# A change to a kernel

A Trainium2 kernel in raw Bass. Each change is traced through the code before it is run; then its result is given, and at the end why.

## The inputs

The reference program's inputs, by name, type and shape:

~~~text
x: float32 [128, 64, 128]
ctx_1024: float32 [128, 64, 128]
mask_BxSxS2_ik1: int32 [128, 64, 64]
L0_attn_Wqkv_w: float32 [384, 128]
L0_attn_Wqkv_b: float32 [384]
L0_attn_out_w: float32 [128, 128]
L0_attn_out_b: float32 [128]
L0_attn_distance_decay: float32 [1]
L0_xattn_Wq: float32 [128, 128]
L0_xattn_bq: float32 [128]
L0_xattn_Wk: float32 [32, 128]
L0_xattn_bk: float32 [32]
L0_xattn_Wv: float32 [32, 128]
L0_xattn_bv: float32 [32]
L0_xattn_Wo: float32 [128, 128]
L0_xattn_bo: float32 [128]
L0_xattn_ln_g: float32 [128]
L0_xattn_ln_b: float32 [128]
L0_ffn_router_w: float32 [8, 128]
L0_ffn_router_b: float32 [8]
L0_ffn_W: float32 [8, 128, 256]
L0_ffn_V: float32 [8, 128, 256]
L0_ffn_W_out: float32 [8, 256, 128]
L1_attn_Wq: float32 [128, 1024]
L1_attn_Wk: float32 [128, 1024]
L1_attn_Wv: float32 [128, 1024]
L1_attn_Wo: float32 [1024, 128]
L1_attn_bo: float32 [128]
L1_xattn_w_cq: float32 [128]
L1_xattn_b_cq: float32 []
L1_xattn_w_c: float32 [128]
L1_xattn_b_c: float32 []
L1_xattn_w_q: float32 [128]
L1_xattn_b_q: float32 []
L1_xattn_W_l: float32 [128, 512]
L1_xattn_b_l: float32 [128]
L1_ffn_wr: float32 [128, 8]
L1_ffn_br: float32 [8]
L1_ffn_w1: float32 [8, 128, 512]
L1_ffn_b1: float32 [8, 512]
L1_ffn_w2: float32 [8, 512, 128]
L1_ffn_b2: float32 [8, 128]
~~~

## The kernel

This version passes the check below. Parts that the changes do not touch are left out, as marked.

~~~python
from contextlib import ExitStack, contextmanager
import numpy as np
import concourse.bass as bass
from concourse import mybir
F32 = mybir.dt.float32
BF16 = mybir.dt.bfloat16
I32 = mybir.dt.int32
U32 = mybir.dt.uint32
ALU = mybir.AluOpType
ACT = mybir.ActivationFunctionType
AX = mybir.AxisListType
P = 128
# ... lines 13 to 20 left out
CAP = 256
# ... lines 22 to 51 left out
def late(t, n):
    return not isinstance(t, int) or t >= n
# ... lines 54 to 189 left out
def small_head_attentions(nc, k):
# ... lines 191 to 195 left out
    with ExitStack() as c:
        def sb(n, shape, dt=F32):
            return c.enter_context(nc.sbuf_tensor(f"sa_{n}", shape, dt))
        def ps(n, shape):
            return c.enter_context(nc.psum_tensor(f"sa_{n}", shape, F32))
# ... lines 201 to 229 left out
        ps_y = ps("ps_y", [P, 512])
# ... lines 231 to 233 left out
        ot_ps, y_ps, xt_ps = (ps_y[:, n * P:(n + 1) * P] for n in range(3))
# ... lines 235 to 299 left out
        def _(pool):
# ... lines 301 to 338 left out
            def step(i, u, cross):
                for stage, behind in ((split_heads, 3), (add_bias, 8), (subtract_max, 4)):
                    n = i - behind
                    if has(n, ITEMS):
                        over = is_cross(n, cross)
                        stage(n, n - NT if over else n, (u - behind) % SLOTS, over)
# ... lines 345 to 348 left out
        def _(pe):
            pe.wait_ge(setup, 2)
            def x_transpose(n, t, v, cross):
# ... lines 352 to 356 left out
                pe.transpose(xt_ps, xn[:, v % 2], k.ident[:]).then_inc(xt_made, 1)
# ... lines 358 to 403 left out
            def p_transpose(n, t, v, cross):
# ... lines 405 to 408 left out
                for m in range(PAIRS):
                    if m % 4 == 0 and has(n + 2, ITEMS):
                        pe.wait_ge(bank_taken, 2 * (n + 2) + 1 + m // 4)
                    mm = pe.transpose(pt_ps[:, m], flat[:, m], k.ident[:])
# ... lines 413 to 424 left out
            def o_transpose(n, t, v, cross):
# ... lines 426 to 430 left out
                pe.transpose(ot_ps, o_sb[:, v % 2].rearrange("p h d -> p (h d)"), k.ident[:]).then_inc(ot_made, 1)
# ... lines 432 to 437 left out
            def step(i, u, cross):
                for stage, behind in ((scores, 4), (project, 2), (o_transpose, 9), (x_transpose, 1), (p_transpose, 6),
                                      (out_project, 9), (project_v, 2), (values, 7)):
                    n = i - behind
                    if has(n, ITEMS):
                        over = is_cross(n, cross)
                        stage(n, n - NT if over else n, (u - behind) % SLOTS, over)
            items(pe, step, 8)
        @block.scalar
        def _(act):
# ... lines 448 to 486 left out
            def step(i, u, cross):
                for stage, behind in ((k_copy, 2), (o_copy, 9), (x_copy, 1), (normalise, 0), (p_copy, 6), (v_copy, 2),
                                      (exponential, 5)):
                    n = i - behind
                    if has(n, ITEMS):
                        over = is_cross(n, cross)
                        stage(n, n - NT if over else n, (u - behind) % SLOTS, over)
# ... lines 494 to 501 left out
        def _(dve):
# ... lines 503 to 573 left out
            def step(i, u, cross):
                for stage, behind in ((weigh, 4), (invert, 8), (q_copy, 2), (divide, 8), (maximum, 4), (residual, 9),
                                      (aggregate, 10), (sums, 9)):
                    n = i - behind
                    if has(n, ITEMS):
                        over = is_cross(n, cross)
                        stage(n, n - NT if over else n, (u - behind) % SLOTS, over)
# ... lines 581 to 586 left out
def project_and_score(nc, k):
    NT = k.tiles
    NG = NT // GROUP
    with ExitStack() as c:
        def sb(n, shape, dt=F32):
            return c.enter_context(nc.sbuf_tensor(f"xp_{n}", shape, dt))
        def banks(n):
            return [c.enter_context(nc.psum_tensor(f"xp_{n}{u}", [P, GROUP, P], F32)) for u in range(2)]
# ... lines 595 to 600 left out
        ps_t, ps_y, ps_x, ps_l = banks("t"), banks("y"), banks("x"), banks("l")
# ... lines 602 to 623 left out
        def _(pe):
            def o_transpose(g):
                if g >= 2:
                    pe.wait_ge(ot_ready, g - 1)
                for n in range(GROUP):
                    mm = pe.transpose(ps_t[g % 2][:, n], k.o_all[:, g * GROUP + n], k.ident[:])
                mm.then_inc(ot_made, 1)
            def project(g):
# ... lines 632 to 634 left out
                for n in range(GROUP):
                    mm = pe.matmul(ps_y[g % 2][:, n], ot[:, g % 2, n], k.x_wo_centred[:], start=True, stop=True)
                mm.then_inc(y_made, 1)
            def x_transpose(g):
# ... lines 639 to 641 left out
                for n in range(GROUP):
                    mm = pe.transpose(ps_x[g % 2][:, n], k.x_res[:, g * GROUP + n], k.ident[:])
# ... lines 644 to 662 left out
        def _(act):
# ... lines 664 to 668 left out
            def x_copy(g):
# ... lines 670 to 672 left out
                act.copy(xt[:, g % 2], ps_x[g % 2][:]).then_inc(xt_ready, 1)
# ... lines 674 to 684 left out
        def _(dve):
            def residual(g):
# ... lines 687 to 690 left out
                for n in range(GROUP):
                    t = g * GROUP + n
                    op = dve.scalar_tensor_tensor(out=k.x_res[:, t], in0=ps_y[g % 2][:, n], scalar=k.o_scale[:, t:t + 1],
# ... lines 694 to 752 left out
def chosen_slots(nc, k, name, top, slots, xn_dram=None):
    NT = k.tiles
    NS = slots
    with ExitStack() as c:
        def sb(n, shape, dt=F32):
            return c.enter_context(nc.sbuf_tensor(f"{name}_{n}", shape, dt))
# ... lines 759 to 796 left out
        ps_l = c.enter_context(nc.psum_tensor(f"{name}_l", [P, 512], F32))
# ... lines 798 to 955 left out
def two_expert_ffn(nc, k):
    NT = k.tiles
    with ExitStack() as c:
        def sb(n, shape, dt=F32):
            return c.enter_context(nc.sbuf_tensor(f"m0_{n}", shape, dt))
# ... lines 961 to 970 left out
        ps_t = c.enter_context(nc.psum_tensor("m0_t", [P, 512], F32))
        ps_h = [c.enter_context(nc.psum_tensor(f"m0_h{n}", [P, 2, 2, CAP], F32)) for n in range(2)]
        ps_y = c.enter_context(nc.psum_tensor("m0_y", [P, 512], F32))
# ... lines 974 to 976 left out
        hid_ready, y_made, y_ready = sem("hid_ready"), sem("y_made"), sem("y_ready")
# ... lines 978 to 1001 left out
        def _(pe):
            def transposes(e):
                if e:
                    pe.wait_ge(xt_ready, e)
                for half in range(HALVES):
                    pe.wait_ge(gathered[HALVES * e + half], 16)
                    mm = pe.transpose(ps_t[:, half * P:(half + 1) * P], xg[:, HALVES * e + half], k.ident[:])
                mm.then_inc(xt_made, 1)
            def hidden(e):
                pe.wait_ge(xt_ready, e + 1)
                if e >= 2:
                    pe.wait_ge(hid_ready, e - 1)
                for n, weight in ((1, k.f0_v), (0, k.f0_w)):
                    for f in range(2):
                        mm = pe.matmul(ps_h[e % 2][:, n, f], weight[:, e, f * P:(f + 1) * P], xgt[:, e % 2],
                                       start=True, stop=True)
                mm.then_inc(h_made, 1)
            def output(e):
                pe.wait_ge(hid_ready, e + 1)
                if e:
                    pe.wait_ge(y_ready, e)
                for half in range(HALVES):
                    for f in range(2):
                        mm = pe.matmul(ps_y[:, half * P:(half + 1) * P], hid[:, e % 2, f, half * P:(half + 1) * P],
# ... lines 1026 to 1035 left out
        def _(act):
            for i in range(NE + 2):
# ... lines 1038 to 1042 left out
                if 1 <= i <= NE:
                    e = i - 1
                    act.wait_ge(h_made, e + 1)
                    if e >= 2:
                        act.wait_ge(hid_ready, e - 1)
                    act.activation(gate[:, e % 2], ps_h[e % 2][:, 1], ACT.Silu).then_inc(gate_ready, 1)
                if i >= 2:
                    e = i - 2
                    act.wait_ge(y_made, e + 1)
                    act.copy(y[:, HALVES * e:HALVES * (e + 1)].rearrange("p n c -> p (n c)"), ps_y[:, 0:CAP])\
# ... lines 1053 to 1061 left out
        def _(dve):
            for e in range(NE):
# ... lines 1064 to 1066 left out
                dve.tensor_tensor(hid[:, e % 2], ps_h[e % 2][:, 0], gate[:, e % 2], ALU.mult).then_inc(hid_ready, 1)
# ... lines 1068 to 1088 left out
def wide_head_attention(nc, k):
# ... lines 1090 to 1093 left out
    with ExitStack() as c:
        def sb(n, shape, dt=F32):
            return c.enter_context(nc.sbuf_tensor(f"wa_{n}", shape, dt))
        def ps(n, shape):
            return c.enter_context(nc.psum_tensor(f"wa_{n}", shape, F32))
# ... lines 1099 to 1178 left out
        def _(pool):
# ... lines 1180 to 1207 left out
            def step(i, u):
                for stage, behind in ((rotate(1), 2), (divide, 4), (add_bias, 5), (rotate(0), 1), (subtract_max, 3),
# ... lines 1210 to 1213 left out
                    if has(i - behind, NT):
                        stage(i - behind, (u - behind) % 2)
# ... lines 1216 to 1222 left out
        def _(pe):
            def x_transpose(i, t, v):
# ... lines 1225 to 1227 left out
                pe.transpose(ps_o[:, 1, 0], xn[:, v % 2], k.ident[:]).then_inc(xt_made, 1)
# ... lines 1229 to 1266 left out
            def p_transpose(i, t, v):
# ... lines 1268 to 1271 left out
                for m in range(PAIRS):
                    mm = pe.transpose(pt_ps[:, m], flat[:, m], k.ident[:])
# ... lines 1274 to 1296 left out
            def step(i, u):
                for stage, behind in ((project(0), 1), (out_project, 5), (x_transpose, 0), (scores, 3), (project(1), 1),
                                      (p_transpose, 4), (project_v, 2), (values, 4)):
                    if has(i - behind, NT):
                        stage(i, i - behind, (u - behind) % 4)
            pipeline(pe, NT, step, LAST, 4, 8)
        @block.scalar
        def _(act):
# ... lines 1305 to 1341 left out
            def step(i, u):
# ... lines 1343 to 1350 left out
                for stage, behind in ((o_copy, 5), (v_copy, 3), (normalise, 0), (x_copy, 0), (p_copy, 4), (exponential, 3)):
# ... lines 1352 to 1358 left out
                    if has(i - behind, NT):
                        stage(i - behind, (u - behind) % 4)
            pipeline(act, NT, step, LAST, 4, 40)
        @block.vector
        def _(dve):
# ... lines 1364 to 1415 left out
            def step(i, u):
                def when(stage, behind):
                    if has(i - behind, NT):
                        stage(i - behind, (u - behind) % 2)
# ... lines 1420 to 1448 left out
def context_scores(nc, k):
    NT = k.tiles
    NG = NT // GROUP
    with ExitStack() as c:
        def sb(n, shape, dt=F32):
            return c.enter_context(nc.sbuf_tensor(f"cs_{n}", shape, dt))
        def banks(n):
            return [c.enter_context(nc.psum_tensor(f"cs_{n}{u}", [P, 512], F32)) for u in range(2)]
# ... lines 1457 to 1466 left out
        ps_x, ps_s, ps_a = banks("x"), banks("s"), banks("a")
# ... lines 1468 to 1503 left out
        def _(pe):
            def x_transpose(g):
# ... lines 1506 to 1508 left out
                for n in range(GROUP):
                    xn_of = k.xn_first[:, g, n] if g < k.first_groups else xn[:, g % 2, n]
                    mm = pe.transpose(ps_x[g % 2][:, n * P:(n + 1) * P], xn_of, k.ident[:])
# ... lines 1512 to 1522 left out
            def att_transpose(g):
# ... lines 1524 to 1526 left out
                for pair in range(GROUP // 2):
                    mm = pe.transpose(ps_a[g % 2][:, pair * P:(pair + 1) * P],
                                      att[:, g % 2, 2 * pair:2 * pair + 2].rearrange("p n s -> p (n s)"), k.ident[:])
# ... lines 1530 to 1547 left out
        def _(act):
# ... lines 1549 to 1560 left out
            def x_copy(g):
                act.wait_ge(xt_made, g + 1)
                act.copy(k.xt_all[:, rows(g)].rearrange("p n c -> p (n c)"), ps_x[g % 2][:]).then_inc(xt_ready, 1)
# ... lines 1564 to 1622 left out
def context_mix(nc, k):
    NT = k.tiles
    NG = NT // GROUP
    with ExitStack() as c:
        def sb(n, shape, dt=F32):
            return c.enter_context(nc.sbuf_tensor(f"cm_{n}", shape, dt))
        def pair_of_banks(n):
            return c.enter_context(nc.psum_tensor(f"cm_{n}", [P, 2, 512], F32))
# ... lines 1631 to 1717 left out
        def _(pe):
            def row_weights_in():
                pe.transpose(ps_w[0:NT, 0:P], k.row_max[:], k.ident[:]).then_inc(m_made, 1)
            def row_weights_out():
                pe.wait_ge(w_ready, 1)
                pe.transpose(ps_w[:, P:P + NT], tw[:].rearrange("n b s -> n (b s)"), k.ident[0:NT, 0:NT]).then_inc(w_made, 1)
# ... lines 1724 to 1819 left out
                   .then_inc(x_added, 1)
                if g >= 2:
                    dve.wait_ge(scores_kept, g - 1)
                dve.tensor_tensor(by_pair(x_scores[:, g % 2]), z_ps[g % 2][:, :, :, P + NE:P + 2 * NE],
                                  k.ln_std[:, rows(g)].rearrange("p (h n) -> p h n", n=2).unsqueeze(3)
                                  .to_broadcast([P, 2, 2, NE]), ALU.mult).then_inc(x_scored, 1)
            def sums(g):
                dve.wait_ge(x_scored, g + 1)
                dve.tensor_tensor(by_pair(k.logits[:, rows(g)]), z_ps[g % 2][:, :, :, P:P + NE], by_pair(x_scores[:, g % 2]),
                                  ALU.add).then_inc(scores_kept, 1)
                dve.wait_ge(x_added, g + 1)
                for n in range(GROUP):
                    op = dve.bn_stats(halves[:, g * GROUP + n], k.x_res[:, g * GROUP + n])
                op.then_inc(summed, 1)
            row_weights()
            for i in range(NG + 2):
                if i >= 2:
                    residual(i - 2)
                    sums(i - 2)
                if k.first_groups <= i + 1 < NG:
                    add_up(i + 1)
                if i < NG:
                    by_mean(i)
            dve.wait_ge(scores_kept, NG)
            dve.tensor_tensor(k.logits[:], k.logits[:], bc(k.bl_scores[:], 1, NT), ALU.add).then_inc(bl_added, 1)
            dve.wait_ge(summed, NG)
            scales_from_halves(dve, k, halves[:], k.mean_var, k.ln_scale[:], k.ln_shift[:], from_halves, newton)
            dve.wait_ge(bl_added, 1)
            finish_scores(dve, k, k.f1_rb, scored)
def one_expert_ffn(nc, k, out_rows):
    NT = k.tiles
    NS = NT + NE - 1
    FF = 4
    DEEP = 8
    AHEAD = 5
    with ExitStack() as c:
        def sb(n, shape, dt=F32):
            return c.enter_context(nc.sbuf_tensor(f"m1_{n}", shape, dt))
        new_sem = c.enter_context(stage_semaphores(nc))
        def sem(n):
            return new_sem(f"m1_{n}")
        WIDTH = k.l1_ffn.shape[2]
        xg = sb("xg", [P, DEEP, 2 * P])
        wt = sb("wt", [P, 4, WIDTH])
        xt = sb("xt", [P, 4, P])
        hid = sb("hid", [P, 4, FF, P])
        xb = sb("xb", [P, 4, P])
        y = sb("y", [P, DEEP, P])
        w1, b1 = wt[:, :, 0:FF * P], wt[:, :, FF * P:FF * P + FF]
        w2 = wt[:, :, FF * P + FF:2 * FF * P + FF].rearrange("p b (f c) -> p b f c", c=P)
        b2 = wt[:, :, 2 * FF * P + FF:WIDTH]
        ps_x = [c.enter_context(nc.psum_tensor(f"m1_x{n}", [P, 512], F32)) for n in range(2)]
        ps_h = [c.enter_context(nc.psum_tensor(f"m1_h{n}", [P, FF, P], F32)) for n in range(4)]
        ps_y = [c.enter_context(nc.psum_tensor(f"m1_y{n}", [P, 512], F32)) for n in range(2)]
        gathered, scattered = k.gathered1, k.scattered1
        wt_ready, xt_made, xt_ready = (sem(n) for n in ("wt_ready", "xt_made", "xt_ready"))
        h_made, hid_ready, y_made, xb_ready, y_ready = (sem(n) for n in ("h_made", "hid_ready", "y_made", "xb_ready",
                                                                          "y_ready"))
        nc.scalar.preload_act_table(ACT.Gelu)
        block = c.enter_context(nc.Block())
        @block.gpsimd
        def _(pool):
            def gather(t):
                if t >= DEEP:
                    pool.wait_ge(xt_made, t - DEEP + 1)
                    pool.wait_ge(xb_ready, t - DEEP + 1)
                pool.indirect_dma_start(xg[:, t % DEEP], None, k.xx_rows,
                                        bass.IndirectOffsetOnAxis(ap=k.gather_idx[:, t:t + 1], axis=0))\
                    .then_inc(gathered[t % DEEP], 16)
            def scatter(t):
                pool.wait_ge(y_ready, t + 1)
                pool.indirect_dma_start(out_rows, bass.IndirectOffsetOnAxis(ap=k.scatter_idx[:, t:t + 1], axis=0),
                                        y[:, t % DEEP], None, bounds_check=NT * P - 1, oob_is_err=False)\
                    .then_inc(scattered[t % DEEP], 16)
            for i in range(NS + AHEAD + 3):
                if i < NS:
                    gather(i)
                if i >= AHEAD + 3:
                    scatter(i - AHEAD - 3)
            for n in range(DEEP):
                pool.wait_ge(scattered[n], 16 * len(range(n, NS, DEEP)))
        @block.tensor
        def _(pe):
            def transpose(t, v):
                pe.wait_ge(gathered[v], 16 + 2 * (t - v))
                if late(t, 2):
                    pe.wait_ge(xt_ready, t - 1)
                pe.transpose(ps_x[v % 2][:, 0:P], xg[:, v, P:2 * P], k.ident[:]).then_inc(xt_made, 1)
            def hidden(t, v):
                pe.wait_ge(xt_ready, t + 1)
                pe.wait_ge(wt_ready, t + 1)
                if late(t, 4):
                    pe.wait_ge(hid_ready, t - 3)
                for f in range(FF):
                    mm = pe.matmul(ps_h[v % 4][:, f], w1[:, v % 4, f * P:(f + 1) * P], xt[:, v % 4], start=True, stop=True)
                mm.then_inc(h_made, 1)
            def output(t, v):
                pe.wait_ge(hid_ready, t + 1)
                if late(t, 2):
                    pe.wait_ge(y_ready, t - 1)
# ... lines 1920 to 1929 stand in the diff
            def x_copy(t, v):
                act.wait_ge(xt_made, t + 1)
                if late(t, 4):
                    act.wait_ge(h_made, t - 3)
                act.copy(xt[:, v % 4], ps_x[v % 2][:, 0:P]).then_inc(xt_ready, 1)
            def gelu(t, v):
                act.wait_ge(h_made, t + 1)
                if late(t, 4):
                    act.wait_ge(y_made, t - 3)
                for f in range(FF):
                    op = act.activation(hid[:, v % 4, f], ps_h[v % 4][:, f], ACT.Gelu, bias=b1[:, v % 4, f:f + 1])
                op.then_inc(hid_ready, 1)
            def step(i, u):
                for stage, behind in ((x_copy, 0), (gelu, 2)):
                    if has(i - behind, NS):
                        stage(i - behind, (u - behind) % DEEP)
            pipeline(act, NS, step, 2, DEEP)
        @block.vector
        def _(dve):
            def expert_of(t):
                return dve.value_load(k.tile_expert[0:1, t:t + 1], min_val=0, max_val=NE - 1)
            def copy_weights(t, expert):
                if t >= 4:
                    dve.wait_ge(hid_ready, t - 3)
                    dve.wait_ge(y_made, t - 3)
                    dve.wait_ge(xb_ready, t - 3)
                dve.tensor_reduce(wt[:, t % 4], k.l1_ffn[:, expert].unsqueeze(2), AX.X, ALU.max).then_inc(wt_ready, 1)
            def add_bias(t):
                dve.wait_ge(wt_ready, t + 1)
                dve.wait_ge(gathered[t % DEEP], 16 * (t // DEEP + 1))
                if t >= 4:
                    dve.wait_ge(y_ready, t - 3)
                dve.tensor_tensor(xb[:, t % 4], xg[:, t % DEEP, 0:P], b2[:, t % 4], ALU.add).then_inc(xb_ready, 1)
            def add_up(t):
                dve.wait_ge(xb_ready, t + 1)
                if t >= DEEP:
                    dve.wait_ge(scattered[t % DEEP], 16 * (t // DEEP))
                dve.wait_ge(y_made, t + 1)
                dve.tensor_tensor(y[:, t % DEEP], ps_y[t % 2][:, 0:P], xb[:, t % 4], ALU.add).then_inc(y_ready, 1)
            expert = expert_of(0)
            for i in range(NS + 4):
                if i < NS:
                    copy_weights(i, expert)
                if i + 1 < NS:
                    expert = expert_of(i + 1)
                if i >= 4:
                    add_up(i - 4)
                if i < NS:
                    add_bias(i)
def issue_loads(queue, loads, loaded):
    for tile, src in loads:
        queue.dma_start(tile, src).then_inc(loaded, 16)
def build(nc, a):
    NT = a["x"].shape[0]
    k = Kept(NT)
    with ExitStack() as outer:
        new_sem = outer.enter_context(stage_semaphores(nc))
        k.gathered0 = [new_sem(f"gathered0_{n}") for n in range(NE * CAP // P)]
        k.added0 = [new_sem(f"added0_{e}") for e in range(NE)]
        k.gathered1 = [new_sem(f"gathered1_{n}") for n in range(8)]
        k.scattered1 = [new_sem(f"scattered1_{n}") for n in range(8)]
        k.x_loaded = [new_sem(f"x_loaded{g}") for g in range(NT // GROUP)]
        k.ffn_loaded = new_sem("ffn_loaded")
        def res(n, shape, dt=F32, src=None, stack=outer, loads=None):
            t = stack.enter_context(nc.sbuf_tensor(n, shape, dt))
            if src is not None:
                loads.append((t[:], src))
            return t
        def rows(n):
            return a[n].to_broadcast([P, a[n].shape[1]])
        k.in_x, k.in_mask, k.in_ctx_t, k.in_dist, k.in_dd = a["x"], a["mask"], a["ctx_t"], a["dist"], a["dd"]
        k.in_ctx, k.xx_dram = a["ctx"], a["xx_dram"]
        k.xx_rows = k.xx_dram.rearrange("n p c -> (n p) c")
        k.choice_dram, k.xn_dram, k.w_dram = a["choice_dram"], a["xn_dram"], a["w_dram"]
        k.in_index, k.in_tile_number = a["index"], a["tile_number"]
        k.xn_rows = k.xn_dram.rearrange("n p c -> (n p) c")
        k.first_loads = []
        k.later_loads = []
        def first(n, shape, dt=F32, src=None):
            return res(n, shape, dt, src, outer, k.first_loads)
# ... lines 2010 to 2018 left out
        k.ident = first("ident", [P, P], src=a["ident"])
# ... lines 2020 to 2028 left out
        k.before = later("before", [P, P], BF16, src=a["before"])
# ... lines 2030 to 2103 left out
        FF = a["f1_w1"].shape[2]
# ... lines 2105 to 2123 left out
def _layout(v):
# ... lines 2125 to 2130 left out
    o["ident"] = np.eye(P, dtype=f)
# ... lines 2132 to 2212 left out
~~~

## The check

Each version is built for the chip and then run in the instruction-level simulator with its race detector on. The run must end, and the outputs must be finite and agree with the reference within bounds. A version can fail by a data race, a semaphore race, a deadlock, NaN or inf, wrong values, a read of memory that it has not written, or a refusal by the build. The simulator fills memory that was never written with NaN and refuses most reads of bytes that still belong to an earlier tile.

## Change 1, to the kernel above

~~~diff
--- before.py
+++ after.py
@@ -1920,10 +1920,14 @@
                 for f in range(FF):
                     mm = pe.matmul(ps_y[v % 2][:, 0:P], hid[:, v % 4, f], w2[:, v % 4, f], start=(f == 0), stop=(f == FF - 1))
                 mm.then_inc(y_made, 1)
+            def keep_on(room):
+                pe.matmul(room, k.ident[:], k.ident[:], start=True, stop=True)
             def step(i, u):
                 for stage, behind in ((transpose, 0), (hidden, 2), (output, 4)):
                     if has(i - behind, NS):
                         stage(i - behind, (u - behind) % DEEP)
+                        if behind:
+                            keep_on(ps_x[u % 2][:, behind * 64:behind * 64 + P])
             pipeline(pe, NS, step, 4, DEEP)
         @block.scalar
         def _(act):
~~~

### Trace

1. Diff, in order.
 - Hunk line 1: a new helper `keep_on(room)` on the tensor queue. It is one matmul with `k.ident[:]` as both operands, `start=True, stop=True`, and no wait or increment.
 - Hunk line 2: in `step`, after `hidden` (behind 2) and after `output` (behind 4), `keep_on(ps_x[u % 2][:, behind * 64:behind * 64 + P])`. It touches PSUM tensors `m1_x0` and `m1_x1`, columns 128:256 and 256:384. No semaphore, pool or shape changes.

2. Is the instruction legal? `k.ident` is `first("ident", [P, P], src=a["ident"])`, F32 by default, loaded and already used by `transpose` on this queue. Stationary is 128x128, moving is 128 columns, output is [128, 128] F32. The largest column is 384, below the 512 of `[P, 512]`, so the output stays in one 2 KiB bank. TensorE writing PSUM is allowed. This closes.

3. Does `start=True` damage data? The Trainium skill (PSUM page) says the flag clears the written bits over the whole bank for the quadrants touched, not the bytes. The only other writer of `ps_x` is `pe.transpose(ps_x[v % 2][:, 0:P], ...)`, which does not accumulate. The accumulating group is in `ps_y[v % 2]`, with `start=(f == 0)`, and its matmuls are all issued before `keep_on`; `ps_y` is another tensor of a full bank. Columns 128:384 are read by nobody. Values in 0:128 survive, so wrong sums do not follow from the flag.

4. Semaphores. `keep_on` increments nothing, and `mm.then_inc(h_made, 1)` and `mm.then_inc(y_made, 1)` stay on their own matmuls. All counts are as before, and there is no added wait to close a cycle. Deadlock and semaphore races close here.

5. Who else uses the bank? ScalarE: `act.wait_ge(xt_made, t + 1)` then `act.copy(xt[:, v % 4], ps_x[v % 2][:, 0:P])`, which increments `xt_ready`. Question: is each `keep_on` ordered with the copy of the tile in the same bank? The columns are disjoint, but the bank and all four quadrants are the same. The Trainium skill (PSUM page) says accesses by two engines to one bank and quadrant at once collide even at disjoint columns, and that guarding goes by bank and quadrant.

6. First trips. i=0, u=0: `transpose(0)` into bank 0, no `keep_on`. i=1: `transpose(1)` into bank 1. i=2, u=2:
 - `transpose(2)` waits `xt_ready >= 1`, so copy 0 is done. It writes bank 0 and brings `xt_made` to 3.
 - `hidden(0)` waits `xt_ready >= 1` and `wt_ready >= 1`.
 - `keep_on` writes `ps_x[0]`, columns 128:256.
 - On ScalarE, `x_copy(2)` needs only `xt_made >= 3`, so it may read `ps_x[0]` from the moment `transpose(2)` finishes. Its completion would be `xt_ready = 3`, and TensorE has waited only for 1.
 Nothing orders that read with the matmul in either direction: ScalarE does not wait for `keep_on`, and TensorE does not wait for copy 2.

7. Middle trip, i=10, u=2 by slot. `transpose(10)` goes to bank 0, `xt_made` becomes 11. `hidden(8)` waits `xt_ready >= 9`, `wt_ready >= 9`, `hid_ready >= 5`. Could `hid_ready` imply copy 10? ScalarE issues `x_copy(i)` before `gelu(i - 2)`, so copy 10 stands before `gelu(8)`, and 5 covers only `gelu(4)`. `output(6)` waits `hid_ready >= 7`, which is `gelu(6)`, issued in step 8 before `x_copy(9)`; `y_ready >= 5` follows earlier work still. Neither reaches `xt_ready >= 11`. Both `keep_on` matmuls at this step are therefore unordered with copy 10.

8. Last trips. At i=NS there is no `transpose`. `hidden(NS - 2)` waits `xt_ready >= NS - 1`, which covers copy NS-2, the last reader of bank NS % 2. At i=NS+1, `hidden(NS - 1)` waits `xt_ready >= NS`, covering the other bank. The tail is ordered; the conflict is in trips 2 to NS-1. The body of `pipeline` is left out, but the order inside `step` is printed.

9. Weighing. No illegal operand, lost count or wrong value was found. One fault stands: TensorE writes a PSUM bank just handed to ScalarE for reading, with no wait between, on nearly every trip. Disjoint columns do not excuse it, because the bank is the unit of conflict. Whether the accesses overlap in time depends on the schedule, but the missing order exists on every schedule, so the forecast is the race detector reporting a PSUM bank conflict between `keep_on` and `x_copy`, earliest at i=2.

Verdict before the run: it fails with a data race (chance of passing: 8 in 100).

### Result

The version failed with a data race.

~~~text
PsumBankConflict: PSUM bank conflict (core 0): Activation READ(m1_x0) and the earlier PE WRITE(m1_x0) both use PSUM bank 0, partitions 0-31, and nothing orders them: the earlier instruction is PE instruction #12879 and engine Activation is only synchronized with PE instructions through #12874.
Prior Instruction I-20710 :  PE Matmult out=[dt.float32@m1_x0_set+128:[[512, 128], [1, 128]]] in=[dt.float32@ident_set:[[128, 128], [1, 128]], dt.float32@ident_set:[[128, 128], [1, 128]]] start_tensor_calc=True stop_tensor_calc=True tile_size=(128, 128) tile_position=(0, 0) 
Current Instruction I-21147 : ACT TensorCopy wait:S[m1_xt_made]>=3 out=[dt.float32@m1_xt_set+256:[[512, 128], [1, 128]]] in=[dt.float32@m1_x0_set:[[512, 128], [1, 128]]]  update:S[m1_xt_ready]++1
Prior Instruction Traceback:
  File
~~~

## Trying a fix

Step 6 found this: I-20710, PE instruction #12879, is `keep_on` after `hidden(0)`; I-21147, waiting `m1_xt_made` >= 3, is `x_copy(2)`, synchronized only through #12874. Issuing `transpose` last puts both `keep_on` writes between the old copy, awaited by `hidden`, and the new one.

~~~diff
--- before.py
+++ after.py
@@ -1924,5 +1924,5 @@
                 pe.matmul(room, k.ident[:], k.ident[:], start=True, stop=True)
             def step(i, u):
-                for stage, behind in ((transpose, 0), (hidden, 2), (output, 4)):
+                for stage, behind in ((hidden, 2), (output, 4), (transpose, 0)):
                     if has(i - behind, NS):
                         stage(i - behind, (u - behind) % DEEP)
~~~

At step i, `hidden(i - 2)` waits `xt_ready >= i - 1`, so the bank's previous copy is finished. Both `keep_on` matmuls then precede `transpose(i)`, whose `xt_made` increment releases `x_copy(i)`. The new risk is a cycle, since `transpose(i)` now stands behind more waits; those ask only for work fed by earlier transposes. Counts and the tail are unchanged. The left-out body of `pipeline` is the remaining doubt, and a small one. Chance of passing: 92 in 100.

The patched version passed the check.

The pass confirms that the new order leaves no conflict the check reports and no deadlock; the patched version was not run on a chip. It cures the fault and keeps both `keep_on` calls. Given up: `x_copy(i)` may no longer run beside that step's `hidden` and `output`. A wait for that step's own copy, `xt_ready >= i + 1` while i < NS, before `keep_on` is another place to mend; it was not run. "Only work fed by earlier transposes" is too wide: `wt_ready` 1 comes from `copy_weights(0)`, which waits on no transpose.

## Why change 1 failed

The rule that decides is on the Trainium skill's PSUM page: engines must be kept apart by bank and quadrant, so disjoint columns do not help. Before the change the bank's next writer was a `transpose`, which waits `pe.wait_ge(xt_ready, t - 1)`, so the earlier copy was finished. A chip is exposed too: the page measured a collision error and mostly wrong reads for overlapping accesses. Not run here.

The trace in hindsight. Step 6 decided it, and the message bears it out. Step 3 is wrong that the matmuls of the `ps_y` group are all issued before `keep_on`: the `keep_on` after `hidden` stands before that step's group. Its conclusion stands, since no `keep_on` splits a group and `ps_y` has its own bank. Step 7's middle trip recounts correctly: at i=10 the waits reach `xt_ready` 9, `hid_ready` 7 and `y_ready` 5, none of which covers copy 10. Step 8's tail also holds, since `hidden(NS - 2)` waits for `xt_ready` NS - 1; in the patched version that same kind of wait in `hidden` protects every trip, because the bank's new `transpose` comes after both `keep_on` calls. The first run settles that the checker objects despite disjoint columns. The later trips and the pair after `output` were not run to a report. The body of `pipeline` is left out, but the finding does not rest on it.

To carry over. When a TensorE write is added to a PSUM bank, check that every other engine's read or write in that bank and in a quadrant it writes, whatever the columns, has been waited for before it or is not released until after it.
